# A change to a kernel

A Trainium2 kernel in Tile. Each change is traced through the code before it is run; then its result is given, and at the end why.

## The inputs

From the reference program:

~~~python
kernel_name = 'mk_perceiver_d1_seqx_r2_65d88d'
~~~

The reference program's inputs, by name, type and shape:

~~~text
x: float32 [1, 512, 512]
ctx_1024: float32 [1, 8192, 512]
L0_xattn_Wq: float32 [512, 1024]
L0_xattn_bq: float32 [1024]
L0_xattn_Wk: float32 [512, 1024]
L0_xattn_bk: float32 [1024]
L0_xattn_Wv: float32 [512, 1024]
L0_xattn_bv: float32 [1024]
L0_xattn_Wo: float32 [1024, 512]
L0_xattn_bo: float32 [512]
L0_attn_norm1_w: float32 [512]
L0_attn_norm2_w: float32 [512]
L0_attn_in_proj_w: float32 [2048, 512]
L0_attn_conv_w: float32 [1024, 1, 4]
L0_attn_conv_b: float32 [1024]
L0_attn_x_proj_w: float32 [64, 1024]
L0_attn_dt_proj_w: float32 [1024, 32]
L0_attn_dt_proj_b: float32 [1024]
L0_attn_A_log: float32 [1024, 16]
L0_attn_D: float32 [1024]
L0_attn_out_proj_w: float32 [512, 1024]
L0_attn_w1: float32 [2048, 512]
L0_attn_w3: float32 [2048, 512]
L0_attn_w2: float32 [512, 2048]
L0_ffn_router_w: float32 [16, 512]
L0_ffn_gate_up_w: float32 [16, 512, 1024]
L0_ffn_down_w: float32 [16, 512, 512]
L0_ffn_shared_gate_w: float32 [1024, 512]
L0_ffn_shared_up_w: float32 [1024, 512]
L0_ffn_shared_down_w: float32 [512, 1024]
~~~

## The kernel

This version passes the check below. Parts that the changes do not touch are left out, as marked.

~~~python
from contextlib import ExitStack
import concourse.bass as bass
import concourse.tile as tile
from concourse import mybir
from concourse.masks import make_identity
from concourse._compat import with_exitstack
F16 = mybir.dt.float16
F32 = mybir.dt.float32
AF = mybir.ActivationFunctionType
ALU = mybir.AluOpType
AX = mybir.AxisListType
PSUM = bass.MemoryType.PSUM
DRAM = bass.MemoryType.DRAM
P = 128
NQ = 512
DM = 512
NC4 = DM // P
NPAIR = 8
CH = 512
NCH = 8192 // CH
NT = CH // P
WS = 16.0
WF = 64.0
# ... lines 24 to 29 stand in the diff
    const = ctx.enter_context(tc.tile_pool(name="const", bufs=1))
    scr = ctx.enter_context(tc.tile_pool(name="scr", bufs=1, space=DRAM))
    ident = const.tile([P, P], F32, name="ident")
    make_identity(nc, ident)
    x_sb = const.tile([P, 4, DM], F32, name="x_sb")
    oT = const.tile([P, 2, NPAIR, NQ], F16, name="oT", tag="big16")
# ... lines 36 to 44 stand in the diff
    }
    y_d = scr.tile([(16 + NOV) * P, DM], F32, name="y_d")
    xd_d = scr.tile([(16 + NOV) * P, 2 * DM], F16, name="xd_d")
    def norm_stats(pool, src, tag):
        st = pool.tile([P, 4, 6], F32, name=f"st_{tag}", tag="st")
        mv = pool.tile([P, 4, 2], F32, name=f"mv_{tag}", tag="mv")
        for i in range(4):
            nc.vector.bn_stats(st[:, i, :], src[:, i, :])
            nc.vector.bn_aggr(mv[:, i, :], st[:, i, :])
        return mv
    def layernorm(pool, dst, src, tag, eps=1e-5):
        mv = norm_stats(pool, src, tag)
        rs = pool.tile([P, 4], F32, name=f"rs_{tag}", tag="rs")
        nc.vector.tensor_scalar(rs, mv[:, :, 1], eps, None, ALU.add)
        nc.scalar.activation(rs, rs, AF.Sqrt)
        nc.vector.reciprocal(rs, rs)
        for i in range(4):
            nc.vector.tensor_scalar(
                dst[:, i, :], src[:, i, :], mv[:, i, 0:1], rs[:, i : i + 1], ALU.subtract, ALU.mult
            )
    def rmsnorm(pool, dst, src, tag, eps=1e-6):
        mv = norm_stats(pool, src, tag)
        ms = pool.tile([P, 4], F32, name=f"ms_{tag}", tag="ms")
        nc.vector.tensor_mul(ms, mv[:, :, 0], mv[:, :, 0])
        nc.vector.tensor_add(ms, ms, mv[:, :, 1])
        nc.vector.tensor_scalar(ms, ms, eps, None, ALU.add)
        nc.scalar.activation(ms, ms, AF.Sqrt)
        nc.vector.reciprocal(ms, ms)
        for i in range(4):
            nc.vector.tensor_scalar(dst[:, i, :], src[:, i, :], ms[:, i : i + 1], None, ALU.mult)
    def transpose_split(psp, tag, src, hi, lo, scale=None, full=None):
        for d in range(NC4):
            pt = psp.tile([P, NQ], F32, name=f"pt_{tag}", tag=tag)
            for i in range(4):
                nc.tensor.transpose(pt[:, i * P : (i + 1) * P], src[:, i, d * P : (d + 1) * P], ident)
            if scale is None:
                nc.scalar.copy(hi[:, d, :], pt)
                nc.vector.tensor_tensor(lo[:, d, :], pt, hi[:, d, :], ALU.subtract)
                if full is not None:
                    nc.scalar.copy(full[:, d, :], pt)
            else:
                sc = scale[:, d : d + 1]
                nc.scalar.activation(hi[:, d, :], pt, AF.Copy, scale=sc)
                nc.vector.scalar_tensor_tensor(lo[:, d, :], pt, sc, hi[:, d, :], ALU.mult, ALU.subtract)
    def split_dve(hi, lo, src):
        nc.vector.tensor_copy(hi, src)
        nc.vector.tensor_tensor(lo, src, hi, ALU.subtract)
    nc.scalar.preload_act_table_set("natural_log_exp_and_others")
    late, attn = ExitStack(), ExitStack()
# ... lines 94 to 122 stand in the diff
    bq_sb = sb1.tile([P, NPAIR], F32, name="bq_sb")
    bk_sb = sb1.tile([P, NPAIR], F32, name="bk_sb")
    bv_sb = L.tile([P, NPAIR], F32, name="bv_sb")
    nc.sync.dma_start(bq_sb, a["bq"])
# ... lines 127 to 144 stand in the diff
        nc.sync.dma_start(bo_bc, a["bo"].to_broadcast((P, DM)))
        for i in range(4):
            nc.gpsimd.tensor_tensor(x_sb[:, i, :], x_sb[:, i, :], bo_bc, ALU.add)
    def mm3(ps, wh, wl, xh, xl, n, start=True, stop=True):
        for i in range(n):
# ... lines 150 to 171 stand in the diff
            u = sb3.tile([P, 2, 2, CH], F16, name="ctxc", tag="phl" if c % 2 else "ctxc", bufs=4)
            t.append(u)
            f = sb2.tile([P, 2, CH], F32, name="cf", tag="p32", bufs=4)
            nc.sync.dma_start(f, a["ctx"][c][:, j : j + 2])
            if j:
                nc.vector.tensor_copy(u[:, 0], f)
            else:
                nc.scalar.copy(u[:, 0], f)
            nc.vector.tensor_tensor(u[:, 1], f, u[:, 0], ALU.subtract)
            nc.sync.dma_start(ctx_d[c][:, j // 2], u)
        return t
    def ctx_load(c):
        t = []
        for j in range(2):
            u = sb3.tile([P, 2, 2, CH], F16, name="ctxc", tag="ctxc", bufs=4)
            nc.sync.dma_start(u, ctx_d[c][:, j])
            t.append(u)
        return t
    def kproj_units(p, c, ct, w, ks):
        wh, wl = w
        ps = ps_j.tile([P, CH], F32, name="psk", tag="pj")
        for i in range(NC4):
            nc.tensor.matmul(ps, lhsT=wh[:, i, :], rhs=ct[i // 2][:, 0, i % 2, :], start=i == 0, stop=False)
# ... lines 195 to 216 stand in the diff
            sl = slice((2 * j + t) * P, (2 * j + t + 1) * P)
            for i in range(NC4):
                nc.tensor.matmul(ps[:, t, :], lhsT=ct[i // 2][:, 0, i % 2, sl], rhs=wh[:, i, :], start=i == 0, stop=False)
# ... lines 220 to 257 stand in the diff
            nc.sync.dma_start(
# ... lines 259 to 376 stand in the diff
                    u = next(side[0], None)
# ... lines 378 to 459 stand in the diff
        for k in range(16 + NOV):
            nc.sync.dma_start(xd_d[k * P : (k + 1) * P, :], zero)
            if k >= 16 + MOV:
                nc.sync.dma_start(y_d[k * P : (k + 1) * P, :], zero.bitcast(F32))
            if k % 4 == 3 or k == 15 + NOV:
                yield
        for name in mlp_d:
            for i, dst in enumerate(mlp_d[name]):
                f = sb2.tile([P, 1024], F32, name="mpf", tag="wst", bufs=1)
                nc.sync.dma_start(f, a[name][:, i])
                yield
                for h in range(2):
                    sl = slice(h * 512, h * 512 + 512)
                    hl = sb2.tile([P, 2, 512], F16, name="mph", tag="t2k", bufs=2)
                    nc.vector.tensor_scalar(hl[:, 0], f[:, sl], WF, None, ALU.mult)
                    nc.vector.scalar_tensor_tensor(hl[:, 1], f[:, sl], WF, hl[:, 0], ALU.mult, ALU.subtract)
                    nc.sync.dma_start(dst[:, :, sl], hl)
# ... lines 477 to 550 stand in the diff
    for _ in tl:
        pass
def tail(tc, a, out, const, scr, ident, x_sb, mlp_d, oT, y_d, xd_d, psums):
    nc = tc.nc
    IW = 1.0 / WF
# ... lines 556 to 562 stand in the diff
        return st.enter_context(tc.tile_pool(name=name, bufs=1, side=side, reuse_waits="tile"))
    T, F = pool(es, "T", "left"), pool(es, "F", "left")
    m1, m2 = pool(M, "m1", "left"), pool(M, "m2", "left")
# ... lines 566 to 572 stand in the diff
        nc.scalar.activation(out_, t, AF.Ln)
        nc.scalar.activation(out_, out_, AF.Exp, scale=-0.5)
        w = T.tile([P, n], F32, name=f"nw_{tag}", tag=f"nwt{n}", bufs=2)
        nc.vector.tensor_mul(w, out_, out_)
        nc.vector.tensor_mul(w, w, t)
        nc.vector.tensor_scalar(w, w, -0.5, 1.5, ALU.mult, ALU.add)
        nc.vector.tensor_mul(out_, out_, w)
    def stats(src, n, tag):
        st = T.tile([P, n, 6], F32, name=f"st_{tag}", tag=f"st{n}", bufs=2)
        mv = T.tile([P, n, 2], F32, name=f"mv_{tag}", tag=f"mv{n}", bufs=2)
        for i in range(n):
            nc.vector.bn_stats(st[:, i, :], src[:, i, :])
            nc.vector.bn_aggr(mv[:, i, :], st[:, i, :])
        return mv
    def small(n, name):
        return T.tile([P, n], F32, name=name, tag=f"sm{n}", bufs=6)
    def transposeT(src, hi, lo, scale=None):
        for dd in (0, 2):
            pt = ps_j.tile([P, 2, H], F32, name="pt", tag="pj")
            for d in range(2):
                for i in range(2):
                    nc.tensor.transpose(
                        pt[:, d, i * P : (i + 1) * P], src[:, i, (dd + d) * P : (dd + d + 1) * P], ident
                    )
            if scale is None:
                nc.scalar.copy(hi[:, dd : dd + 2, :], pt)
                nc.vector.tensor_tensor(lo[:, dd : dd + 2, :], pt, hi[:, dd : dd + 2, :], ALU.subtract)
            else:
                for d in range(2):
                    sc = scale[:, dd + d : dd + d + 1]
                    nc.scalar.activation(hi[:, dd + d, :], pt[:, d], AF.Copy, scale=sc)
                    nc.vector.scalar_tensor_tensor(
                        lo[:, dd + d, :], pt[:, d], sc, hi[:, dd + d, :], ALU.mult, ALU.subtract
                    )
    def mm_block(ps, w, j, xh, xl, first=True):
        wr = w.rearrange("p x (b d m) -> p x b d m", b=2, d=NC4)
        for i in range(NC4):
            nc.tensor.matmul(ps, lhsT=wr[:, 0, j, i, :], rhs=xh[:, i, :], start=i == 0, stop=False)
            nc.tensor.matmul(ps, lhsT=wr[:, 0, j, i, :], rhs=xl[:, i, :], start=False, stop=False)
            nc.tensor.matmul(ps, lhsT=wr[:, 1, j, i, :], rhs=xh[:, i, :], start=False, stop=i == NC4 - 1)
    def mm_down(ps, xh, xl, w, j, start, stop):
        wh, wl = w[:, 0, j * 512 : j * 512 + 512], w[:, 1, j * 512 : j * 512 + 512]
        nc.tensor.matmul(ps, lhsT=xh, rhs=wh, start=start, stop=False)
        nc.tensor.matmul(ps, lhsT=xh, rhs=wl, start=False, stop=False)
        nc.tensor.matmul(ps, lhsT=xl, rhs=wh, start=False, stop=stop)
    nw = T.tile([P, 2, NC4], F32, name="nw")
    nc.sync.dma_start(nw[:, 0], a["nw1"])
    nc.sync.dma_start(nw[:, 1], a["nw2"])
# ... lines 621 to 626 left out
    nc.scalar.activation(Av, Av, AF.Exp)
    nc.vector.tensor_scalar(Av, Av, -1.0, None, ALU.mult)
# ... lines 629 to 633 left out
    nc.scalar.activation(xpw[:, 0], xpf, AF.Copy, scale=WF)
    nc.vector.scalar_tensor_tensor(xpw[:, 1], xpf, WF, xpw[:, 0], ALU.mult, ALU.subtract)
# ... lines 636 to 640 left out
    for h in range(2):
        sl = slice(h * 512, h * 512 + 512)
        dtf = m2.tile([32, 512], F32, name="dtf", tag="w2k", bufs=5)
        nc.sync.dma_start(dtf, a["dtw"][:, sl])
        nc.scalar.activation(dtw[0:32, sl], dtf, AF.Copy, scale=WF)
        nc.vector.scalar_tensor_tensor(dtw[64:96, sl], dtf, WF, dtw[0:32, sl], ALU.mult, ALU.subtract)
        dbf = m2.tile([1, 512], F32, name="dbf", tag="w2k", bufs=5)
        nc.sync.dma_start(dbf, a["dtb"][:, sl])
        dbh = m2.tile([1, 2, 512], F16, name="dbh", tag="w2k", bufs=5)
        nc.scalar.activation(dbh[:, 0], dbf, AF.Copy, scale=WF)
        nc.vector.scalar_tensor_tensor(dbh[:, 1], dbf, WF, dbh[:, 0], ALU.mult, ALU.subtract)
        nc.sync.dma_start(dtw[96:97, sl], dbh[:, 0])
        nc.sync.dma_start(dtw[97:98, sl], dbh[:, 1])
    nc.scalar.copy(dtw[32:64], dtw[0:32])
    u_sb = T.tile([P, 4, DM], F32, name="u_sb")
# ... lines 656 to 660 left out
    bc_d = [scr.tile([32, H], F32, name=f"bc_d{s}") for s in range(2)]
    def wload(n, i):
        w = F.tile([P, 2, 1024], F16, name="wpm", tag="wpm", bufs=5)
        nc.sync.dma_start(w, mlp_d[n][i])
# ... lines 665 to 667 left out
    def prep(s):
        ts_ = slice(2 * s, 2 * s + 2)
        cols = slice(s * H, s * H + H)
        mv = stats(x_sb[:, ts_, :], 2, f"l1{s}")
        v1, r1, v2, r2 = (small(2, f"{n}{s}") for n in ("v1", "r1", "v2", "r2"))
        nc.vector.tensor_scalar(v1, mv[:, :, 1], 1e-5, None, ALU.add)
# ... lines 674 to 676 left out
        nc.vector.tensor_scalar(v2, v2, 1e-6, None, ALU.add)
        rsqrt(r2, v2, 2, f"b{s}")
        nc.vector.tensor_mul(r2, r2, r1)
        h = F.tile([P, 2, DM], F32, name="h", tag="h", bufs=1)
        for i in range(2):
            nc.vector.tensor_scalar(
                h[:, i], x_sb[:, 2 * s + i], mv[:, i, 0:1], r2[:, i : i + 1], ALU.subtract, ALU.mult
            )
        for i in range(2):
            nc.vector.tensor_scalar(
                u_sb[:, 2 * s + i], x_sb[:, 2 * s + i], mv[:, i, 0:1], r1[:, i : i + 1], ALU.subtract, ALU.mult
            )
        hp = m2.tile([P, 2, NC4, H], F16, name="hT", bufs=2)
        hT[s] = hp
        transposeT(h, hp[:, 0], hp[:, 1], scale=nw[:, 0])
        yield
        xs = m2.tile([P, 2, 8, H], F16, name="xs")
        xcs = []
        def silu_split(s, i, src):
            for j in range(2):
                e = 2 * i + j
                nc.scalar.activation(xin[s][:, e], src[:, j], AF.Silu, bias=cb[:, e : e + 1])
                nc.scalar.activation(xs[:, 0, e, :], src[:, j], AF.Silu, bias=cb[:, e : e + 1])
            es_ = slice(2 * i, 2 * i + 2)
            nc.vector.tensor_tensor(xs[:, 1, es_, :], xin[s][:, es_], xs[:, 0, es_, :], ALU.subtract)
        for i in range(4):
            wi = wload("inp", i)
            ps = ps_j.tile([P, 2, H], F32, name="pxz", tag="pj")
            for j in range(2):
                mm_block(ps[:, j, :], wi, j, hp[:, 0], hp[:, 1])
            xp = m2.tile([P, 2, H + 3], F32, name="xp", bufs=2)
            nc.scalar.activation(xp[:, :, 3:], ps, AF.Copy, scale=IW)
# ... lines 709 to 711 left out
            if s:
                pc = ps_j.tile([P, 2, H], F32, name="pc", tag="pj")
                for j in range(2):
                    e = 2 * i + j
                    dg = m2.tile([P, 4, P], F32, name="dg", tag="w2k", bufs=5)
                    for q in range(4):
                        nc.scalar.activation(dg[:, q], ident, AF.Copy, scale=cw[:, e, q : q + 1])
# ... lines 719 to 748 left out
        nc.scalar.activation(xd, psd, AF.Copy, scale=IW)
# ... lines 750 to 758 left out
        for nq in range(4):
# ... lines 760 to 764 left out
    def delta(s, q):
# ... lines 766 to 771 left out
        rl = w2("rl")
        nc.scalar.activation(ex, pd, AF.Abs, scale=IW)
        nc.scalar.activation(rl, pd, AF.Relu, scale=IW)
        nc.scalar.activation(ex, ex, AF.Exp, scale=-1.0)
# ... lines 776 to 788 left out
        nc.scalar.activation(zs, pz, AF.Silu, scale=IW)
# ... lines 790 to 792 left out
    def scan(s, b):
        q, j = b // 2, b % 2
        if j == 0:
            dlu[s, q].append(ps_s.tile([P, 2, H], F32, name="py", tag="pss"))
        dl, du, zs, py = dlu[s, q]
        for nq in range(4):
# ... lines 799 to 818 left out
        dl, du, zs, py = dlu.pop((s, q))
# ... lines 820 to 823 left out
    def outproj(s, yT, h2, fill=None):
        wout = [wload("outp", i) for i in range(4)]
        for i in range(2):
            px = ps_j.tile([P, DM], F32, name="px", tag="pj")
            for k in range(8):
                sl = slice(i * P, (i + 1) * P)
# ... lines 830 to 833 left out
        ms, rr = small(2, f"ms{s}"), small(2, f"rr{s}")
# ... lines 835 to 845 left out
    def ffn(s, h2, names, pm):
        nf = len(mlp_d[names[0]])
        for f2 in range(nf):
            wg, wu, wd = (wload(n, f2) for n in names)
            pg = ps_j.tile([P, 2, H], F32, name="pg", tag="pj")
            pu = ps_j.tile([P, 2, H], F32, name="pu", tag="pj")
# ... lines 852 to 862 left out
            for i in range(2):
                sl = slice(i * P, (i + 1) * P)
# ... lines 865 to 876 left out
    def ln2(s, xT, fill=lambda: None):
# ... lines 878 to 890 left out
        pl = ps_j.tile([P, 2, 16], F32, name="plg", tag="pj")
        for i in range(2):
            sl = slice(i * P, (i + 1) * P)
# ... lines 894 to 904 left out
    def wo_proj(s):
        w = [wload("Wo", i) for i in range(4)]
        for i in range(2 * s, 2 * s + 2):
            px = ps_j.tile([P, DM], F32, name="pwo", tag="pj")
            sl = slice(i * P, (i + 1) * P)
# ... lines 910 to 913 left out
    for _ in wo_proj(0):
        yield False
    for _ in prep(0):
# ... lines 917 to 929 left out
    for _ in wo_proj(1):
# ... lines 931 to 936 left out
    for i, (s, q) in enumerate(seq):
# ... lines 938 to 942 left out
        if (s, q) == (1, 0):
            outproj(0, yTs[-1], h2s[0])
            ml = ffn(0, h2s[0], MLP, [acc(3), acc(3)])
            yTs.append(m3.tile([P, 2, 8, H], F16, name="yT", bufs=2))
# ... lines 947 to 961 left out
    for _ in ml:
# ... lines 963 to 1000 left out
    for _ in mlp1:
# ... lines 1002 to 1008 left out
    mx = G.tile([P, 4, 8], F32, name="mx8")
# ... lines 1010 to 1061 left out
    ct = G.tile([P, NOV, 16], F32, name="ct")
# ... lines 1063 to 1080 left out
    def moe_in(k):
        xd = g2.tile([P, 2, NC4, P], F16, name="xd", bufs=3)
        nc.sync.dma_start(xd, xd_d[k * P : (k + 1) * P, :].rearrange("t (x d m) -> t x d m", x=2, d=NC4))
        pt = ps_j.tile([P, 2, NC4, P], F16, name="pxd", tag="pj")
# ... lines 1085 to 1090 left out
    def moe_up(xk, ws, mid):
        pg = ps_j.tile([P, 512], F32, name="pmg", tag="pj")
        pu = ps_j.tile([P, 512], F32, name="pmu", tag="pj")
# ... lines 1094 to 1103 left out
        nc.scalar.activation(g, pg, AF.Silu, scale=IW)
# ... lines 1105 to 1109 left out
    def moe_turn(gg):
        pt = ps_j.tile([P, 2, NC4, P], F16, name="pmt", tag="pj")
# ... lines 1112 to 1118 left out
        py = acc(k % 4)
# ... lines 1120 to 1127 left out
        nc.scalar.activation(yo, py, AF.Copy, scale=IW)
# ... lines 1129 to 1143 left out
    for _ in rs0:
        pass
    for _ in ffn(1, xT1, RS, [acc(3), acc(3)]):
# ... lines 1147 to 1223 left out
~~~

## The check

Each version is built for the chip and then run in the instruction-level simulator with its race detector on. The run must end, and the outputs must be finite and agree with the reference within bounds. A version can fail by a data race, a semaphore race, a deadlock, NaN or inf, wrong values, a read of memory that it has not written, or a refusal by the build. The simulator fills memory that was never written with NaN and refuses most reads of bytes that still belong to an earlier tile. Tile gives a tile its slot at its first write; tiles of one tag take their slots in the order in which the code first writes them, while other ready work may be reordered; a deadlock over slots is found when the kernel is built.

## Change 1, to the kernel above

~~~diff
--- before.py
+++ after.py
@@ -24,6 +24,11 @@
 PSHIFT = 6.93
 NOV, MOV = 7, 2
 VW = 130
+NPASS = NPAIR // 2
+NDC = NCH // 2
+HQ = NQ // 2
+NSTEP = 32
+PASSN = 16 * (4 * 2592 + 8 * 406) + 2 * 2592 + 600
 @with_exitstack
 def perceiver_layer(ctx: ExitStack, tc: tile.TileContext, a: dict, out: bass.AP):
     nc = tc.nc
@@ -36,9 +41,10 @@
     oTh, oTl = oT[:, 0], oT[:, 1]
     ctx_d = [scr.tile([P, 2, 2, 2, CH], F16, name=f"ctx_d{c}") for c in range(NCH)]
     v_d = [
-        [scr.tile([P, NT, 4, VW], F16, name=f"v_d{g}_{c}") for c in range(NCH)]
-        for g in range(4)
+        [scr.tile([P, 2 * NT, 4, VW], F16, name=f"v_d{g}_{c}") for c in range(NDC)]
+        for g in range(NPASS)
     ]
+    k_d = [[scr.tile([P, 2, 2 * CH], F16, name=f"k_d{p}_{c}") for c in range(NDC)] for p in range(NPAIR)]
     mlp_d = {
         n: [scr.tile([P, 2, 1024], F16, name=f"{n}_d{i}") for i in range(k)]
         for n, k in (("inp", 8), ("outp", 4), ("w1", 8), ("w3", 8), ("w2", 8), ("rsg", 4), ("rsu", 4), ("rsd", 4), ("Wo", 4))
@@ -94,29 +100,28 @@
     def R(es, name, bufs):
         return es.enter_context(tc.tile_pool(name=name, bufs=bufs, side="right", reuse_waits="tile"))
     ps_s = ctx.enter_context(tc.tile_pool(name="ps_s", bufs=3, space=PSUM))
-    ps_o = ctx.enter_context(tc.tile_pool(name="ps_o", bufs=2, space=PSUM))
+    ps_o = ctx.enter_context(tc.tile_pool(name="ps_o", bufs=1, space=PSUM))
+    ps_x = ctx.enter_context(tc.tile_pool(name="ps_x", bufs=1, space=PSUM))
     ps_j = ctx.enter_context(tc.tile_pool(name="ps_j", bufs=3, space=PSUM))
     L = R(late, "late", 1)
     sb1 = R(attn, "a1", 1)
     sb2 = R(attn, "a2", 2)
     sb3 = R(attn, "a3", 3)
-    NK = NCH + 4
-    last = [((NPAIR - 1) * NCH + c) % NK for c in range(NCH)]
-    ktiles = [(L if i in last else sb1).tile([P, 2, CH], F16, name=f"k{i}") for i in range(NK)]
     NB = 3
     btiles = []
     for i in range(NB):
-        b = L.tile([P, 2, CH], F16, name=f"kb{i}")
+        b = L.tile([P, 2, 2 * CH], F16, name=f"kb{i}")
         nc.gpsimd.memset(b[64:128], 0.0)
         nc.gpsimd.memset(b[64:65], WS * 8.0)
         btiles.append(b)
+    NQT = 4
     qlms = []
-    qhhs = [(L if i == (NPAIR - 1) % 3 else sb1).tile([P, 2, NQ], F16, name=f"qhh{i}") for i in range(3)]
-    for i in range(3):
-        t = (L if i == (NPAIR - 1) % 3 else sb1).tile([P, 2, NQ], F16, name=f"qlm{i}")
+    qhhs = [(L if i == (NPAIR - 1) % NQT else sb1).tile([P, 2, NQ], F16, name=f"qhh{i}") for i in range(NQT)]
+    for i in range(NQT):
+        t = (L if i == (NPAIR - 1) % NQT else sb1).tile([P, 2, NQ], F16, name=f"qlm{i}")
         nc.gpsimd.memset(t[64:128], 0.0)
         qlms.append(t)
-    vss = [sb1.tile([P, 2, 4, VW], F16, name=f"vs{i}") for i in range(2)]
+    vss = [sb1.tile([P, 2, 4, VW], F16, name=f"vs{i}") for i in range(3)]
     for t in vss:
         nc.gpsimd.memset(t[:, :, :, 128:129], WS)
         nc.gpsimd.memset(t[:, :, :, 129:130], 0.0)
@@ -127,18 +132,18 @@
     nc.sync.dma_start(bk_sb, a["bk"])
     nc.sync.dma_start(bv_sb, a["bv"])
     nc.vector.tensor_scalar(bk_sb, bk_sb, WS, None, ALU.mult)
-    def load_w(src, n, tag, stage=("wst", 1)):
+    def load_w(src, n, tag, stage=("wst", 1), bufs=2):
         st = sb2.tile([P, NC4, n], F32, name=f"wst_{tag}", tag=stage[0], bufs=stage[1])
         nc.sync.dma_start(st, src)
-        hi = sb2.tile([P, NC4, n], F16, name=f"wh_{tag}", tag=f"wh{tag}")
-        lo = sb2.tile([P, NC4, n], F16, name=f"wl_{tag}", tag=f"wl{tag}")
+        hi = sb2.tile([P, NC4, n], F16, name=f"wh_{tag}", tag=f"wh{tag}", bufs=bufs)
+        lo = sb2.tile([P, NC4, n], F16, name=f"wl_{tag}", tag=f"wl{tag}", bufs=bufs)
         nc.scalar.activation(hi, st, AF.Copy, scale=WS)
         nc.vector.scalar_tensor_tensor(lo, st, WS, hi, ALU.mult, ALU.subtract)
         return hi, lo
     xTh = sb1.tile([P, NC4, NQ], F16, name="xTh")
     xTl = sb1.tile([P, NC4, NQ], F16, name="xTl")
     def first_norm():
-        xn = sb2.tile([P, 4, DM], F32, name="xn", tag="runm", bufs=1)
+        xn = sb2.tile([P, 4, DM], F32, name="xn", tag="runm0", bufs=1)
         layernorm(sb1, xn, x_sb, "ln0")
         transpose_split(ps_j, "pj", xn, xTh, xTl)
         bo_bc = sb2.tile([P, DM], F32, name="bo_bc", tag="t2k", bufs=2)
@@ -150,22 +155,25 @@
             nc.tensor.matmul(ps, lhsT=wh(i), rhs=xh(i), start=start and i == 0, stop=False)
             nc.tensor.matmul(ps, lhsT=wh(i), rhs=xl(i), start=False, stop=False)
             nc.tensor.matmul(ps, lhsT=wl(i), rhs=xh(i), start=False, stop=stop and i == n - 1)
-    def qproj(p, w=None):
-        wh, wl = w or load_w(a["Wq"][p], P, "q")
+    state = [dict() for _ in range(NPAIR)]
+    def qproj(p, w):
+        wh, wl = w
         ps = ps_j.tile([P, NQ], F32, name=f"psq{p}", tag="pj")
         mm3(ps, lambda i: wh[:, i, :], lambda i: wl[:, i, :], lambda i: xTh[:, i, :], lambda i: xTl[:, i, :], NC4)
         q32 = sb2.tile([P, NQ], F32, name="q32", tag="t2k", bufs=2)
         nc.scalar.activation(q32, ps, AF.Identity, bias=bq_sb[:, p : p + 1], scale=1.0 / WS)
-        hl = sb2.tile([P, 2, NQ], F16, name="qhl", tag="t2k", bufs=2)
-        split_dve(hl[:, 0, :], hl[:, 1, :], q32)
-        qhh = qhhs[p % 3]
-        qlm = qlms[p % 3]
+        qh = sb2.tile([P, NQ], F16, name="qh", bufs=4)
+        ql = sb2.tile([P, NQ], F16, name="ql", tag="t2k", bufs=2)
+        split_dve(qh, ql, q32)
+        qhh = qhhs[p % NQT]
+        qlm = qlms[p % NQT]
         for hh in range(2):
             s = slice(hh * 64, hh * 64 + 64)
-            nc.sync.dma_start(qhh[0:64, hh, :], hl[s, 0, :])
-            nc.sync.dma_start(qhh[64:128, hh, :], hl[s, 0, :])
-            nc.sync.dma_start(qlm[0:64, hh, :], hl[s, 1, :])
-        return qhh, qlm
+            nc.sync.dma_start(qhh[0:64, hh, :], qh[s])
+            nc.sync.dma_start(qhh[64:128, hh, :], qh[s])
+            nc.sync.dma_start(qlm[0:64, hh, :], ql[s])
+        state[p]["q"] = qhh, qlm
+        return qh
     def ctx_first(c):
         t = []
         for j in (0, 2):
@@ -195,22 +203,19 @@
             nc.tensor.matmul(ps, lhsT=wh[:, i, :], rhs=ct[i // 2][:, 1, i % 2, :], start=False, stop=False)
             nc.tensor.matmul(ps, lhsT=wl[:, i, :], rhs=ct[i // 2][:, 0, i % 2, :], start=False, stop=i == NC4 - 1)
             if i < NC4 - 1:
-                yield 3
-        hl = sb3.tile([P, 2, CH], F16, name="khl", bufs=2)
+                yield 648
+        hl = sb3.tile([P, 2, CH], F16, name="khl", bufs=5)
         bk = bk_sb[:, p : p + 1]
         nc.scalar.activation(hl[:, 0, :], ps, AF.Identity, bias=bk)
         nc.vector.scalar_tensor_tensor(hl[:, 1, :], ps, bk, hl[:, 0, :], ALU.add, ALU.subtract)
-        k = ktiles[(p * NCH + c) % NK]
-        for hh in range(2):
-            s = slice(hh * 64, hh * 64 + 64)
-            nc.sync.dma_start(k[0:64, hh, :], hl[s, 0, :])
-            nc.sync.dma_start(k[64:128, hh, :], hl[s, 1, :])
-        ks[c] = k
-        yield 3
+        cs = (c % 2) * CH
+        nc.sync.dma_start(k_d[p][c // 2][:, :, cs : cs + CH], hl)
+        ks[c] = hl
+        yield 648
     vcount = [0]
     def vproj_units(g, c, ct, w, j):
         wh, wl = w
-        vs = vss[vcount[0] % 2]
+        vs = vss[vcount[0] % 3]
         vcount[0] += 1
         ps = ps_j.tile([P, 2, 256], F32, name="psv", tag="pj")
         for t in range(2):
@@ -220,38 +225,47 @@
                 nc.tensor.matmul(ps[:, t, :], lhsT=ct[i // 2][:, 0, i % 2, sl], rhs=wl[:, i, :], start=False, stop=False)
                 nc.tensor.matmul(ps[:, t, :], lhsT=ct[i // 2][:, 1, i % 2, sl], rhs=wh[:, i, :], start=False, stop=i == NC4 - 1)
                 if i == 1 or (i == 3 and t == 0):
-                    yield 3
+                    yield 648
         pv = ps.rearrange("p t (h d) -> p t h d", d=64)
         nc.scalar.copy(vs[:, :, :, 64:128], pv)
         nc.vector.tensor_tensor(vs[:, :, :, 0:64], pv, vs[:, :, :, 64:128], ALU.subtract)
-        nc.sync.dma_start(v_d[g][c][:, 2 * j : 2 * j + 2], vs)
-        yield 3
-    def smax_units(p, c, qhh, ks, runm):
-        k = ks[c]
-        for hh in range(2):
-            sf = sb3.tile([P, 4, CH], F16, name="sf", bufs=2)
-            for qt in range(4):
-                ps = ps_j.tile([P, CH], F32, name="psx", tag="pj")
-                nc.tensor.matmul(ps, lhsT=qhh[:, hh, qt * P : (qt + 1) * P], rhs=k[:, hh, :], start=True, stop=True)
-                nc.scalar.activation(sf[:, qt, :], ps, AF.Copy, scale=1.0 / (8.0 * WS))
-                if qt < 3:
-                    yield 1
-            r = runm[:, hh * 4 : hh * 4 + 4, :]
+        tt = (c % 2) * NT + 2 * j
+        nc.sync.dma_start(v_d[g][c // 2][:, tt : tt + 2], vs)
+        yield 648
+    def smax_units(c, qh, kh, runm, wide):
+        for q2 in range(2):
+            sf = sb3.tile([P, 2, 2, CH], F16, name="sf", bufs=2)
+            pss = []
+            for qi in range(2):
+                qt = 2 * q2 + qi
+                for hh in range(2):
+                    s = slice(hh * 64, hh * 64 + 64)
+                    pool, tag = (ps_s, "pss") if wide and qi else (ps_x, "px") if hh else (ps_j, "pj")
+                    ps = pool.tile([P, CH], F32, name="psx", tag=tag)
+                    nc.tensor.matmul(ps, lhsT=qh[s, qt * P : (qt + 1) * P], rhs=kh[s, 0, :], start=True, stop=True)
+                    pss.append((sf[:, qi, hh, :], ps))
+                if wide and not qi:
+                    continue
+                for dst, ps in pss:
+                    nc.scalar.activation(dst, ps, AF.Copy, scale=1.0 / (8.0 * WS))
+                pss = []
+                if not qi:
+                    yield 406
+            r = runm[:, 2 * q2 : 2 * q2 + 2]
             if c == 0:
                 nc.vector.tensor_copy(r, sf)
             else:
                 nc.vector.tensor_tensor(r, r, sf, ALU.max)
-            yield 1
-    def maxrow_units(p, runm, qlm):
-        m = sb2.tile([P, 8], F32, name="mx")
-        for hh in range(2):
-            r = runm[:, hh * 4 : hh * 4 + 4, :]
-            for w in (256, 128):
-                nc.vector.tensor_tensor(r[:, :, 0:w], r[:, :, 0:w], r[:, :, w : 2 * w], ALU.max)
-            nc.vector.tensor_reduce(m[:, hh * 4 : hh * 4 + 4], r[:, :, 0:128], axis=AX.X, op=ALU.max)
+            yield 626 if wide else 406
+    def maxrow_units(p, runm):
+        qlm = state[p]["q"][1]
+        m = sb2.tile([P, 2, 4], F32, name="mx")
+        for w in (256, 128):
+            nc.vector.tensor_tensor(runm[:, :, :, 0:w], runm[:, :, :, 0:w], runm[:, :, :, w : 2 * w], ALU.max)
+        nc.vector.tensor_reduce(m.rearrange("p h q -> p q h"), runm[:, :, :, 0:128], axis=AX.X, op=ALU.max)
         yield 0
         pt = ps_j.tile([P, P], F32, name="ptm", tag="pj")
-        nc.tensor.transpose(pt[0:8, :], m, ident)
+        nc.tensor.transpose(pt[0:8, :], m.rearrange("p h q -> p (h q)"), ident)
         r = sb2.tile([8, P], F16, name="mrow")
         nc.scalar.activation(r, pt[0:8, :], AF.Copy, bias=PSHIFT, scale=-1.0)
         for hh in range(2):
@@ -259,118 +273,82 @@
                 qlm[64:65, hh, :].rearrange("o (a b) -> o a b", b=P), r[hh * 4 : hh * 4 + 4, :]
             )
         state[p]["ready"] = True
-        yield 0
+        yield 300
     bcount = [0]
-    def main_load(p, c, ks):
-        g, pp = p // 2, p % 2
+    def main_load(p, c):
         b = btiles[bcount[0] % NB]
         bcount[0] += 1
-        nc.sync.dma_start(b[0:64], ks[c][0:64])
-        v = L.tile([P, NT, 2, VW], F16, name="v", bufs=3)
-        nc.sync.dma_start(v, v_d[g][c][:, :, 2 * pp : 2 * pp + 2])
-        return b, v
-    def scores(n, st):
-        c, t = (n % NSTEP) // NT, n % NT
-        b, v = st["bv"][c]
-        k, qhh, qlm = st["ks"][c], st["q"][0], st["q"][1]
-        sl = slice(t * P, (t + 1) * P)
+        kd = k_d[p][c].rearrange("(h d) x n -> d x h n", h=2)
+        k = L.tile([P, 2, 2 * CH], F16, name="k", bufs=3)
+        nc.sync.dma_start(k[0:64], kd[:, 0])
+        nc.sync.dma_start(k[64:128], kd[:, 1])
+        nc.sync.dma_start(b[0:64], kd[:, 0])
+        v = L.tile([P, 2 * NT, 2, VW], F16, name="v", bufs=3)
+        nc.sync.dma_start(v, v_d[p // 2][c][:, :, 2 * (p % 2) : 2 * (p % 2) + 2])
+        return k, b, v
+    def scores(u, m, ld, sp):
+        p, h = u
+        k, b, v = ld
+        qhh, qlm = state[p]["q"]
+        qs = slice(h * HQ, (h + 1) * HQ)
         pss = []
-        for hh in range(2):
-            ps = ps_s.tile([P, NQ], F32, name="pss", tag="pss")
+        for i in range(2):
+            t = (m % 4) * 2 + i
+            sl = slice(t * P, (t + 1) * P)
+            ps = ps_s.tile([P, 2, HQ], F32, name="pss", tag="pss")
             pss.append(ps)
-            nc.tensor.matmul(ps, lhsT=k[:, hh, sl], rhs=qhh[:, hh, :], start=True, stop=False)
-            nc.tensor.matmul(ps, lhsT=b[:, hh, sl], rhs=qlm[:, hh, :], start=False, stop=True)
-        p32 = sb2.tile([P, 2, NQ], F32, name="p32", tag="p32", bufs=4)
-        phl = sb3.tile([P, 2, 2, NQ], F16, name="phl", tag="phl", bufs=4)
+            for hh in range(2):
+                nc.tensor.matmul(ps[:, hh], lhsT=k[:, hh, sl], rhs=qhh[:, hh, qs], start=True, stop=False)
+                nc.tensor.matmul(ps[:, hh], lhsT=b[:, hh, sl], rhs=qlm[:, hh, qs], start=False, stop=True)
+        p32 = sp[0].tile([P, 2, 2, HQ], F32, name="p32", tag="p32", bufs=sp[2])
+        phl = sp[1].tile([P, 2, 2, 2, HQ], F16, name="phl", tag="phl", bufs=4)
         ph, pl = phl[:, 0], phl[:, 1]
         sc = 1.0 / (8.0 * WS)
-        cast = n % 2 == 1
-        for hh in range(2):
-            nc.scalar.activation(p32[:, hh], pss[hh], AF.Exp, scale=sc)
+        cast = m % 2 == 1
+        for i in range(2):
+            nc.scalar.activation(p32[:, i], pss[i], AF.Exp, scale=sc)
             if not cast:
-                nc.scalar.activation(ph[:, hh], pss[hh], AF.Exp, scale=sc)
+                nc.scalar.activation(ph[:, i], pss[i], AF.Exp, scale=sc)
         if cast:
             nc.vector.tensor_copy(ph, p32)
         nc.vector.tensor_tensor(pl, p32, ph, ALU.subtract)
-        return v, t, ph, pl
-    def av_block(po, v, t, ph, pl, nq, first, last):
+        return v, ph, pl
+    def av(po, m, x):
+        v, ph, pl = x
+        kw = dict(skip_group_check=True)
+        for i in range(2):
+            t = (m % 4) * 2 + i
+            last = m == NSTEP - 1 and i == 1
+            for hh in range(2):
+                vl, vh1 = v[:, t, hh, 0:64], v[:, t, hh, 64:129]
+                for qt in range(2):
+                    o, qs = po[:, hh, qt, :], slice(qt * P, (qt + 1) * P)
+                    first = m == 0 and i == 0 and hh == 0 and qt == 0
+                    nc.tensor.matmul(o, lhsT=ph[:, i, hh, qs], rhs=vh1, start=first, stop=False, **kw)
+                    nc.tensor.matmul(o[:, 0:64], lhsT=ph[:, i, hh, qs], rhs=vl, start=False, stop=False, **kw)
+                    nc.tensor.matmul(o, lhsT=pl[:, i, hh, qs], rhs=vh1, start=False, stop=last, **kw)
+    def unit_end(u, po, sp):
+        p, h = u
+        oq = sp.tile([P, 2, 2, 64], F32, name="oq", tag="oq", bufs=1)
+        rl = sp.tile([P, 2, 2], F32, name="rl", tag="rl", bufs=1)
+        nc.vector.reciprocal(rl, po[:, :, :, 64])
         for hh in range(2):
-            vl, vh1 = v[:, t, hh, 0:64], v[:, t, hh, 64:129]
-            for qt in range(nq):
-                o, qs = po(hh, qt), slice(qt * P, (qt + 1) * P)
-                kw = dict(skip_group_check=True)
-                nc.tensor.matmul(o, lhsT=ph[:, hh, qs], rhs=vh1, start=first(hh, qt), stop=False, **kw)
-                nc.tensor.matmul(o[:, 0:64], lhsT=ph[:, hh, qs], rhs=vl, start=False, stop=False, **kw)
-                nc.tensor.matmul(o, lhsT=pl[:, hh, qs], rhs=vh1, start=False, stop=last, **kw)
-    def av(n, st, x):
-        v, t, ph, pl = x
-        m = n % NSTEP
-        av_block(
-            lambda hh, qt: st["po"][hh][:, qt, :], v, t, ph, pl, 4,
-            lambda hh, qt: m == 0 and qt == 0, m == NSTEP - 1,
-        )
-    HQ = NQ // 2
-    def scores_half(m, h, st, hp):
-        c, t = m // NT, m % NT
-        b, v = st["bv"][c]
-        k, qhh, qlm = st["ks"][c], st["q"][0], st["q"][1]
-        sl, qs = slice(t * P, (t + 1) * P), slice(h * HQ, (h + 1) * HQ)
-        ps = ps_s.tile([P, 2, HQ], F32, name="psh", tag="pss")
-        for hh in range(2):
-            nc.tensor.matmul(ps[:, hh], lhsT=k[:, hh, sl], rhs=qhh[:, hh, qs], start=True, stop=False)
-            nc.tensor.matmul(ps[:, hh], lhsT=b[:, hh, sl], rhs=qlm[:, hh, qs], start=False, stop=True)
-        p32 = hp[0].tile([P, 2, HQ], F32, name="p32h", tag="p32", bufs=4)
-        phl = hp[1].tile([P, 2, 2, HQ], F16, name="phlh", tag="phl", bufs=4)
-        ph, pl = phl[:, 0], phl[:, 1]
-        sc = 1.0 / (8.0 * WS)
-        nc.scalar.activation(p32, ps, AF.Exp, scale=sc)
-        if m % 4 == 0:
-            nc.vector.tensor_copy(ph, p32)
-        else:
-            nc.scalar.activation(ph, ps, AF.Exp, scale=sc)
-        nc.vector.tensor_tensor(pl, p32, ph, ALU.subtract)
-        return v, t, ph, pl
-    def av_half(m, po, x):
-        v, t, ph, pl = x
-        av_block(
-            lambda hh, qt: po[:, hh, qt, :], v, t, ph, pl, 2,
-            lambda hh, qt: m == 0 and hh == 0 and qt == 0, m == NSTEP - 1,
-        )
-    def turn_out(sp, p, oq, nq, q0):
-        pt = ps_j.tile([P, nq, P], F32, name="pto", tag="pj")
-        for qt in range(nq):
+            nc.vector.tensor_tensor(
+                oq[:, :, hh, :], po[:, hh, :, 0:64], rl[:, hh].unsqueeze(2).to_broadcast((P, 2, 64)), ALU.mult
+            )
+        yield
+        pt = ps_j.tile([P, 2, P], F32, name="pto", tag="pj")
+        for qt in range(2):
             nc.tensor.transpose(pt[:, qt, :], oq[:, qt].rearrange("q h d -> q (h d)"), ident)
         bv = bv_sb[:, p : p + 1]
-        qs = slice(q0, q0 + nq * P)
+        qs = slice(h * HQ, (h + 1) * HQ)
         ptf = pt.rearrange("d q n -> d (q n)")
         nc.scalar.activation(oTh[:, p, qs], ptf, AF.Identity, bias=bv)
         nc.vector.scalar_tensor_tensor(oTl[:, p, qs], ptf, bv, oTh[:, p, qs], ALU.add, ALU.subtract)
-    def quotient(sp, heads, nq):
-        oq = sp.tile([P, nq, 2, 64], F32, name="oq", tag="t2k", bufs=2)
-        for hh, o in enumerate(heads):
-            rl = sp.tile([P, nq], F32, name="rl", tag="rl", bufs=2)
-            nc.vector.reciprocal(rl, o[:, :, 64])
-            nc.vector.tensor_tensor(
-                oq[:, :, hh, :], o[:, :, 0:64], rl.unsqueeze(2).to_broadcast((P, nq, 64)), ALU.mult
-            )
-        return oq
-    def end_half(p, h, po, sp):
-        oq = quotient(sp, [po[:, hh] for hh in range(2)], 2)
-        turn_out(sp, p, oq, 2, h * HQ)
-    def main_end(p, po):
-        oq = quotient(sb2, po, 4)
         yield
-        turn_out(sb2, p, oq, 4, 0)
-        yield
-    NSTEP = NCH * NT
-    state = [dict() for _ in range(NPAIR)]
-    LEAD = 2
-    def vsched(p, c):
-        return [p]
+    passes = [0]
     def filler():
         side = []
-        wvs = {}
-        mr = None
         def pump(k):
             for _ in range(k):
                 while side:
@@ -378,82 +356,69 @@
                     if u is None:
                         side.pop(0)
                         continue
+                    yield u
                     if u:
+                        break
+        def pass_weights(g):
+            pr = (2 * g, 2 * g + 1)
+            return (
+                [load_w(a["Wk"][p], P, "k", bufs=4) for p in pr],
+                load_w(a["Wv"][g], 256, "v"),
+                [load_w(a["Wq"][p], P, "q") for p in pr],
+            )
+        mr = []
+        for g in range(NPASS):
+            pr = (2 * g, 2 * g + 1)
+            if g == 0:
+                wk0 = load_w(a["Wk"][0], P, "k", bufs=4)
+                nct = ctx_first(0)
+                wk = [wk0, load_w(a["Wk"][1], P, "k", ("p32", 4), bufs=4)]
+                wv = load_w(a["Wv"][0], 256, "v", ("p32", 4))
+                nc.sync.dma_start(x_sb, a["x"])
+                wq = [load_w(a["Wq"][p], P, "q", ("t2k", 2)) for p in pr]
+            else:
+                wk, wv, wq = nw
+                qh = [qproj(p, w) for p, w in zip(pr, wq)]
+                yield 2 * 2592
+            runm = [sb2.tile([P, 4, 2, CH], F16, name=f"runm{i}", tag=f"runm{i}", bufs=1) for i in range(2)] if g else None
+            ks = [[None] * NCH for _ in pr]
+            for c in range(NCH):
+                if c == NCH - 2 and g < NPASS - 1:
+                    nw = pass_weights(g + 1)
+                ct = nct
+                nxt = g * NCH + c + 1
+                if nxt < NPASS * NCH:
+                    nct = ctx_first(nxt) if nxt < NCH else ctx_load(nxt % NCH)
+                gens = [kproj_units(p, c, ct, wk[i], ks[i]) for i, p in enumerate(pr)]
+                gens += [vproj_units(g, c, ct, wv, j) for j in range(2)]
+                for n, gen in enumerate(gens):
+                    for u in gen:
                         yield u
-                        break
-        def flush():
+                        yield from pump(1)
+                    if mr and c == 0:
+                        yield from mr.pop(0)
+                if g == 0 and c == 0:
+                    first_norm()
+                    qh = [qproj(p, w) for p, w in zip(pr, wq)]
+                    yield 2 * 2592
+                    runm = [sb2.tile([P, 4, 2, CH], F16, name=f"runm{i}", tag=f"runm{i}", bufs=1) for i in range(2)]
+                side += [smax_units(c, qh[i], ks[i][c], runm[i], g == 0) for i in range(2)]
             while side:
-                for u in side.pop(0):
-                    yield u
-        for p in range(NPAIR):
-            st = state[p]
-            if p == 0:
-                wk = load_w(a["Wk"][0], P, "k")
-                nct = ctx_first(0)
-                wvs[0] = load_w(a["Wv"][0], 256, "v", ("acc0", 2))
-                nc.sync.dma_start(x_sb, a["x"])
-                wq = load_w(a["Wq"][0], P, "q", ("t2k", 2))
-            else:
-                wk, wq = nw
-                st["q"] = qproj(p, wq)
-                runm = sb2.tile([P, 8, CH], F16, name="runm", tag="runm", bufs=1)
-            st["ks"] = [None] * NCH
-            for c in range(NCH):
-                if c == (NCH - 1 if p else NCH - 4) and p < NPAIR - 1:
-                    nw = load_w(a["Wk"][p + 1], P, "k"), load_w(a["Wq"][p + 1], P, "q")
-                    if p % 2:
-                        wvs[p // 2 + 1] = load_w(a["Wv"][p // 2 + 1], 256, "v")
-                ct = nct
-                nxt = p * NCH + c + 1
-                if nxt < NPAIR * NCH:
-                    nct = ctx_first(nxt) if nxt < NCH else ctx_load(nxt % NCH)
-                gens = [kproj_units(p, c, ct, wk, st["ks"])]
-                for x in vsched(p, c):
-                    gens.append(vproj_units(x // 2, c, ct, wvs[x // 2], x % 2))
-                cost = 12 * len(gens) + 8
-                for gen in gens:
-                    for u in gen:
-                        yield u / cost
-                        for v in pump(1 if len(gens) > 1 else 2):
-                            yield v / cost
-                    if mr is not None and c == 1:
-                        for u in mr:
-                            yield 0
-                        mr = None
-                for x in vsched(p, c):
-                    vdone.add((x // 2, c, x % 2))
-                for v in flush():
-                    yield v / cost
-                if p == 0 and c == 0:
-                    first_norm()
-                    st["q"] = qproj(0, wq)
-                    runm = sb2.tile([P, 8, CH], F16, name="runm", tag="runm", bufs=1)
-                if p and c == 0:
-                    mr = maxrow_units(p - 1, prevm, state[p - 1]["q"][1])
-                    yield next(mr)
-                side.append(smax_units(p, c, st["q"][0], st["ks"], runm))
-                yield None
-            prevm = runm
-        for u in flush():
-            yield u / 8
-        yield None
-        mr = maxrow_units(p, runm, st["q"][1])
-        yield next(mr)
-        yield 0.75
-        for u in mr:
-            yield 0
-        yield None
-    vdone = set()
-    PE = {mybir.EngineType.PE}
+                yield from pump(1)
+            mr = [maxrow_units(p, runm[i]) for i, p in enumerate(pr)]
+            for x in mr:
+                yield next(x)
+            if g == NPASS - 1:
+                for x in mr:
+                    yield from x
+            passes[0] = g + 1
     fill = filler()
     done = [0.0]
-    def advance(cells):
-        while done[0] < cells:
-            u = next(fill, 1e9)
-            if u is None:
-                done[0] = float(int(done[0] + 1e-6) + 1 if done[0] - int(done[0]) > 1e-6 else int(done[0]))
-            else:
-                done[0] = min(done[0] + u, float(int(done[0]) + 1 - 1e-4)) if u < 1e8 else 1e9
+    def advance(ns):
+        while done[0] < ns:
+            u = next(fill, None)
+            done[0] = 1e12 if u is None else done[0] + u
+    PE = {mybir.EngineType.PE}
     def weight_prep():
         zero = sb2.tile([P, 2 * DM], F16, name="zero", tag="t2k", bufs=2)
         nc.gpsimd.memset(zero, 0.0)
@@ -477,74 +442,79 @@
                     yield
     ms = ExitStack()
     ms.enter_context(tc.manual_schedule(engines=PE))
-    if True:
-        advance(NCH + LEAD)
-        pend = []
-        early = weight_prep()
-        for n in range((NPAIR - 1) * NSTEP):
-            p, m = n // NSTEP, n % NSTEP
-            st = state[p]
-            if m == 0:
-                assert st.get("ready")
-                st["po"] = [ps_o.tile([P, 4, 65], F32, name=f"po{hh}", tag="po") for hh in range(2)]
-                st["bv"] = {}
-            if m % NT == 0:
-                c = m // NT
-                for cc in (0, 1) if c == 0 else (c + 1,):
-                    if cc < NCH:
-                        assert {(p // 2, cc, 0), (p // 2, cc, 1)} <= vdone
-                        st["bv"][cc] = main_load(p, cc, st["ks"])
-            cur = scores(n, st)
-            tgt = lambda f: (p + 1) * NCH + LEAD + (m + f) / NT
-            advance(tgt(0.5))
-            if len(pend) > 1:
-                av(*pend.pop(0))
-            if p and m == 1:
-                ender = main_end(p - 1, state[p - 1]["po"])
-                next(ender)
-            if p and m == 4:
-                next(ender)
-            advance(tgt(1.0))
-            pend.append((n, st, cur))
-            if 4 <= m < 52 and m % 2 == 0:
-                next(early, None)
-        st = state[NPAIR - 1]
-        assert st.get("ready") and next(early, 1) == 1
-        hp = (sb2, sb3)
-        for h in range(2):
-            po = ps_o.tile([P, 2, 2, 65], F32, name=f"poh{h}", tag="po")
-            q = []
-            st["bv"] = {}
-            for m in range(NSTEP):
-                if m % NT == 0:
-                    c = m // NT
-                    for cc in (0, 1) if c == 0 else (c + 1,):
-                        if cc < NCH:
-                            st["bv"][cc] = main_load(NPAIR - 1, cc, st["ks"])
-                cur = scores_half(m, h, st, hp)
-                if pend:
-                    av(*pend.pop(0))
-                while not pend and len(q) >= 2:
-                    av_half(q[0][0], po, q.pop(0)[1])
-                q.append((m, cur))
-                if h == 0 and m == 1:
-                    ender = main_end(NPAIR - 2, state[NPAIR - 2]["po"])
-                    next(ender)
-                if h == 0 and m == 4:
-                    next(ender)
-                if h == 1:
-                    if m == 0:
-                        tl = tail(tc, a, out, const, scr, ident, x_sb, mlp_d, oT, y_d, xd_d, (ps_s, ps_o, ps_j))
-                        ready = False
-                    if m >= 2 and not ready:
-                        ready = next(tl)
-            for x in q:
-                av_half(x[0], po, x[1])
-            end_half(NPAIR - 1, h, po, hp[0])
-            if h == 0:
-                attn.close()
-                ms.close()
-                hp = (R(late, "late2", 1),) * 2
+    units = [(p, h) for p in range(NPAIR) for h in range(2)]
+    NLAST = len(units) - 1
+    LEAD = 11500
+    loads = {}
+    def load(j):
+        if j < len(units) * NDC:
+            loads[j] = main_load(units[j // NDC][0], j % NDC)
+    while passes[0] < 1:
+        advance(done[0] + 1)
+    start = done[0]
+    load(0)
+    advance(start + LEAD)
+    load(1)
+    pend, enders, early = [], [], weight_prep()
+    NFILL = 12 * NSTEP - 4
+    rate = (NPASS - 1) * PASSN / NFILL
+    sp = (sb2, sb3, 4)
+    po = []
+    def drain():
+        pu, pm, px = pend.pop(0)
+        if pm == 0:
+            po[:] = [ps_o.tile([P, 2, 2, 65], F32, name="po", tag="po")]
+        av(po[0], pm, px)
+        if pm == NSTEP - 1:
+            e = unit_end(pu, po[0], sp[0])
+            next(e)
+            enders.append(e)
+    for n in range(NLAST * NSTEP):
+        u, m = units[n // NSTEP], n % NSTEP
+        if m == 0:
+            assert state[u[0]].get("ready"), u
+        if m % 4 == 0 and n:
+            load(n // 4 + 1)
+        cur = scores(u, m, loads[n // 4], sp)
+        advance(start + LEAD + (n + 0.5) * rate)
+        if enders and m == 4:
+            for _ in enders.pop(0):
+                pass
+        while len(pend) > (2 if m == 2 else 1):
+            drain()
+        advance(start + LEAD + (n + 1.0) * rate)
+        pend.append((u, m, cur))
+        if n < NFILL and n % 2 == 0:
+            next(early, None)
+    while pend:
+        drain()
+    assert next(early, 1) == 1 and next(fill, None) is None
+    while enders:
+        for _ in enders.pop(0):
+            pass
+    attn.close()
+    ms.close()
+    late2 = R(late, "late2", 1)
+    sp = (late2, late2, 3)
+    u = units[NLAST]
+    ready, tl = False, None
+    for m in range(NSTEP):
+        n = NLAST * NSTEP + m
+        if m % 4 == 0:
+            load(n // 4 + 1)
+        cur = scores(u, m, loads[n // 4], sp)
+        while len(pend) > 1:
+            drain()
+        pend.append((u, m, cur))
+        if m == 0:
+            tl = tail(tc, a, out, const, scr, ident, x_sb, mlp_d, oT, y_d, xd_d, (ps_s, ps_o, ps_x, ps_j))
+        for _ in range(2):
+            if m >= 1 and not ready:
+                ready = next(tl)
+    while pend:
+        drain()
+    for _ in enders.pop(0):
+        pass
     while not ready:
         ready = next(tl)
     late.close()
@@ -556,7 +526,8 @@
     H = 256
     I32 = mybir.dt.int32
     U32 = mybir.dt.uint32
-    ps_s, ps_o, ps_j = psums
+    ps_s, ps_o, ps_x, ps_j = psums
+    nacc = [0]
     oTh, oTl = oT[:, 0], oT[:, 1]
     es, M = ExitStack(), ExitStack()
     def pool(st, name, side):
@@ -566,7 +537,10 @@
     def acc(i):
         if i < 3:
             return ps_s.tile([P, DM], F32, name=f"acc{i}", tag="pss")
-        return ps_o.tile([P, DM], F32, name="acc3", tag="po")
+        nacc[0] += 1
+        if nacc[0] % 2:
+            return ps_o.tile([P, DM], F32, name="acc3", tag="po")
+        return ps_x.tile([P, DM], F32, name="acc4", tag="px")
     def lnexp():
         tc.keep_in_program_order(nc.scalar.preload_act_table_set("natural_log_exp_and_others"))
     def rsqrt(out_, t, n, tag):
~~~

### Trace

1. Hunks in order.
- Constants: NPASS=4, NDC=8, HQ=256, NSTEP=32, PASSN=220200.
- DRAM: `v_d` becomes [P,8,4,VW] per double chunk; new `k_d[p][c]` [P,2,1024].
- PSUM pools: `ps_s` 3, `ps_o` 1, new `ps_x` 1, `ps_j` 3. `ktiles` go; `btiles` double; 4 q tiles; 3 `vss`.
- `load_w` takes `bufs`; `xn` moves to tag "runm0".
- `qproj` returns `qh` (bufs 4).
- `kproj_units` stores `hl` (bufs 5) to `k_d` and keeps it in `ks`.
- `vproj_units` writes `v_d[g][c//2]`.
- `smax_units`: K=64 matmuls on `qh[s]`, `kh[s]` into "pj", "px", "pss". `maxrow_units` is reshaped.
- `main_load`, `scores`, `av`, `unit_end` are rewritten, with one "po" tile per unit.
- `filler` handles two pairs per pass; the main loop runs 15 units, and the 16th runs in a loop of its own.
- `tail.acc` alternates `ps_o` and `ps_x`.

2. PSUM space. "pss" [P,2,256] fp32 is 2 KiB, 3 banks; "po" takes 1, "px" 1, "pj" 3. The sum is exactly 8 banks.

3. Do the row-tiled matmuls collide? hh=0 uses partitions 0:64 and hh=1 uses 64:128, which are different row tiles. The Trainium skill, PSUM — Partial Sum Buffer, says that two row tiles must not write one bank at the same time. `ps = pool.tile(...)` sits inside the hh loop, so each matmul has its own live tile and bank. A reused slot is released only after the ScalarE copy has read it. Both operands of a matmul start on the same partition through `s`.

4. Do the PSUM slots cycle in `smax_units`? With `wide` (g=0): qi=0 takes pj and px, and qi=1 takes two "pss". All four copies follow with no yield in between. Pass 0 is fully drained by `while side` before `passes[0]=1`, so `scores` holds no "pss" tile then. Without `wide`: one pj and one px, copied at once. A suspended kproj or vproj holds at most one pj, plus smax 1, and `pto` or `ptm` are consumed without a yield. Three slots suffice. In `scores`, step m takes 2 of the 3 "pss" slots, and the next step's second tile needs only an Exp. That Exp needs a "phl" slot: `pend` holds at most 3 plus the current step, within 4. Odd `ctx_first` tiles use "phl" only in pass 0.

5. `khl` lifetime with bufs=5. For g≥1 a chunk has 16 `pump(1)` calls. An smax yields 4 times (406 at qi=0 and at the end, for each q2), so both finish in 8 pumps. For g=0 each yields twice. Readers of chunk c's two tiles are therefore issued during chunk c+1. Live tiles number at most 4, which is below 5.

6. `runm` with bufs=1. At pass end, `next(x)` issues the folds and the `tensor_reduce` into `m`. The new `runm0` is first written in chunk 1 of the next pass, after those reads. `xn` is read by `transpose_split` before pass 0's smax. `mx` has 2 slots for 2 live tiles. The layouts agree: `sf` is [qi,hh], `runm` is [qt,hh], and `m` written as "p q h" is read as "(h q)", so row hh*4+qt matches `r[hh*4:hh*4+4]`.

7. Weights. "whk" has 4 slots: the current 2 and the next 2. "whv" has 2, one current and one next. "whq" has 2; the next pair is loaded at c=14, long after `qproj` read the old pair. In g=0 two stagings and `bo_bc` pass through "t2k" (2 slots), each read at once; `q32` and `ql` are live together as 2. The "p32" tag takes a 4 KiB `st`, the same size as `p32`.

8. Are the q tiles overwritten too early? `qhhs[p%4]` is a persistent tile, so program order decides the value. Pass g's `qproj` writes pairs 2g and 2g+1 over pairs 2g-4 and 2g-3. The real pass cost is 16·(16·648+8·406)=217856, plus 5184, plus 600, giving 223640. PASSN counts 16·13616=217856+5784=223640. The 220200 in step 1 is wrong, and the constant matches the real cost. rate=3·223640/380≈1765.6. `start` falls just after pass 1's first yield of 5184, because `passes[0]=1` is set inside that `next`. Pass 2's `qproj` (pairs 4,5 onto slots 0,1) then comes after about 218456 more. That is n+f ≥ (218456−11500)/1765.6≈117.2. Pair 0 occupies steps 0–63 and pair 1 steps 64–127. `qproj(5)` overwrites `qhhs[1]` and `qlms[1][0:64]` near n=117, while `scores` for unit (1,1), steps 96–127, still reads them at n=118..127.

9. Check of that count. Within pass 1 after `start`: 16 chunks of 16·648=10368 give 165888. Pumps run in chunks 1–15 plus the final flush, 16·3248=51968. The two `mr` yields add 600. The total is 218456. The following `yield next(x)` calls give 0, and the next `next(fill)` runs `qh = [qproj(p, w) ...]` for p=4 and 5. `advance` proceeds while done < target. At n=117, f=0.5 the target is 11500+117.5·1765.6=218958, above 218456. So `qproj(4)` and `qproj(5)` are issued at n=117, after `scores` of that step. From n=118 on, `qhh, qlm = state[1]["q"]` points to `qhhs[1]`, which now holds pair 5's Q. Tile orders the write before the read, so nothing races, but the scores mix pair 5's Q with pair 1's K. Row 64 still holds pair 1's max until `maxrow_units(5)`, about a pass later.

10. The same at pass 3. `qproj(7)` onto slot 3 comes at 218456+223640=442096, so n≈243.9. Pair 3 runs to step 255, so about 12 steps are corrupted.

11. Finite or not? `ph` is fp16 and holds exp(s−max+6.93), which overflows above about 11.09. Overflow needs a pair 5 score that exceeds pair 1's row maximum over 8192 keys by more than 4.16. With statistically similar heads and moderate scores this is unlikely. The input scale is not printed. The explicit max pass and the hi/lo splits suggest that the scores may be large. The maximum also scales with each query's own norm in each head, so rows differ between pairs. If the score spread is several units, an excess of 4.16 over 256×2 rows is likely, and an inf in `ph` gives −inf in `pl` and NaN in `po`.

12. Remaining places. `ready` for pair 2 is set after the first kproj of pass 2, near n≈121, and for pair 3 shortly after, both before 128. Pass 3 ends near n≈368, ahead of the assertion at 384. `load(32)` at n=124 reads `k_d[4·…]` of pair 2, all written by n=117. `po` uses `start` only on the first matmul, over disjoint columns within 1040 bytes, and `unit_end` reads it before the next allocation. `early` gets 190 calls against about 7+52·3=163 yields. The SBUF total cannot be formed from the printed lines. Part of the tail's use of `acc` is left out.

13. Weighing. The overwrite of the Q tiles in steps 8–10 is certain on every schedule, because it follows from program order, and no race check sees it. The outcome turns on the score magnitude: wrong finite values at moderate scale, NaN at large scale. With layer-normed inputs and ordinary weight scales the scores should stay near unit size, and about a third of the keys are wrong for half of two pairs' queries. The forecast is finite wrong values, with NaN second.

Verdict before the run: it gives wrong values (chance of passing: 7 in 100).

### Result

The version produced NaN or inf.

~~~text
NonfiniteError: phl_11122 has 1 nonfinite elements, 0.000762939453125%
~~~

## Trying a fix

Steps 8 to 11 found it: pair 5's Q meets pair 1's maximum. The percentage for phl_11122 makes it 1 of 131072, one fp16 `ph` half. A fifth Q slot cures it; `qh` and `khl` each need one double-set less and pay its 4 KiB.

~~~diff
--- before.py
+++ after.py
@@ -115,5 +115,5 @@
         nc.gpsimd.memset(b[64:65], WS * 8.0)
         btiles.append(b)
-    NQT = 4
+    NQT = 5
     qlms = []
     qhhs = [(L if i == (NPAIR - 1) % NQT else sb1).tile([P, 2, NQ], F16, name=f"qhh{i}") for i in range(NQT)]
@@ -163,5 +163,5 @@
         q32 = sb2.tile([P, NQ], F32, name="q32", tag="t2k", bufs=2)
         nc.scalar.activation(q32, ps, AF.Identity, bias=bq_sb[:, p : p + 1], scale=1.0 / WS)
-        qh = sb2.tile([P, NQ], F16, name="qh", bufs=4)
+        qh = sb2.tile([P, NQ], F16, name="qh", bufs=2)
         ql = sb2.tile([P, NQ], F16, name="ql", tag="t2k", bufs=2)
         split_dve(qh, ql, q32)
@@ -205,5 +205,5 @@
             if i < NC4 - 1:
                 yield 648
-        hl = sb3.tile([P, 2, CH], F16, name="khl", bufs=5)
+        hl = sb3.tile([P, 2, CH], F16, name="khl", bufs=4)
         bk = bk_sb[:, p : p + 1]
         nc.scalar.activation(hl[:, 0, :], ps, AF.Identity, bias=bk)
~~~

Pair 4 takes the free slot 4 and pair 5 slot 0, idle since step 64. Near step 244 pairs 6 and 7 take slots 1 and 2, idle since 128 and 192. SBUF stays level: 4096 bytes more against 2048 less twice. `qh` is drained before the next pass, and `khl` holds two chunks of two pairs. Left-out lines in the tail may still hide a fault. Chance of passing: 80 in 100.

The patched version passed the check.

The pass confirms that the fifth Q slot removes the overflow and that the build accepts the space. It cures the fault; the patched version was not run on a chip. "`qh` and `khl` each need one double-set less" is false of `khl`, which drops one 2048-byte tile. Neither cut was run alone, nor was the fifth slot without them, so the run does not show that the space had to be found. Issuing pair 5's Q-tile DMAs after the `scores` of step 127, and pair 7's after those of step 255, would also remove the stale pairing, but `ql` would have to keep its slot until then.

## Why change 1 failed

`qhhs` and `qlms` are persistent tiles, so program order fixes which Q `scores` reads. A slot may be rewritten only after the last `scores` of its old pair. The original kernel had three slots and reached `qproj(p+2)` late in pair p, over the finished pair p−1. Two pairs a pass took that protection away. A chip would be harmed too, since the overwrite is in program order (not run).

The trace in hindsight. Steps 8 to 10 found the real cause, and their step numbers hold on recount. Step 11 derived the 4.16 margin and the path to inf.

Step 13 went wrong: "With layer-normed inputs and ordinary weight scales the scores should stay near unit size". The scale was assumed, and the exposure was given only in rows and keys, not counted in elements. Ten steps of 131072 values give 1310720 exponents without a valid bound, and one overflow is met in `phl` before any output comparison. The printed max pass, `PSHIFT = 6.93` and the F16 `phl` showed how narrow the margin was.

Step 12 has slips. `load(32)` reads `k_d[2][0]`. `weight_prep` yields 6+156=162 times, not 163. Pass 3 ends in n=370, not 368. None changes a finding. Step 1's PASSN=220200 is false as well; step 8 corrected it to 223640. The trace named no second fault, and the pass of the patched version shows none.

To carry over. When a change moves the write of a persistent `p % N` tile earlier in a paced generator, compute the step of the overwrite against the last read of the old contents. If the stale pairing removes the max bound before an Exp into fp16, count the exposed elements against the overflow margin before choosing finite wrong values over inf.
